# A change to a kernel

A Trainium2 kernel in Tile. Each change is traced through the code before it is run; then its result is given, and at the end why.

## The inputs

The reference program's inputs, by name, type and shape:

~~~text
L0_attn_a_x: float32 [4, 512, 256]
L0_attn_a_qkv_w: float32 [16, 48]
L0_attn_a_conv_w0: float32 [8, 1, 3, 3]
L0_attn_a_conv_b0: float32 [8]
L0_attn_a_conv_w1: float32 [8, 1, 3, 3]
L0_attn_a_conv_b1: float32 [8]
L0_attn_a_proj_w: float32 [16, 16]
L0_attn_a_proj_b: float32 [16]
L0_attn_a_ln_w: float32 [16]
L0_attn_a_ln_b: float32 [16]
L0_attn_b_w_qkv: float32 [768, 256]
L0_attn_b_b_qkv: float32 [768]
L0_ffn_gate_W_packed: int32 [2048, 128]
L0_ffn_gate_scales: float32 [2048, 8]
L0_ffn_up_W_packed: int32 [2048, 128]
L0_ffn_up_scales: float32 [2048, 8]
L0_ffn_down_W_packed: int32 [256, 1024]
L0_ffn_down_scales: float32 [256, 64]
~~~

## The kernel

This version passes the check below. Parts that the changes do not touch are left out, as marked.

~~~python
from contextlib import ExitStack
import numpy as np
import concourse.bass as bass
import concourse.tile as tile
from concourse import mybir
from concourse.masks import make_identity
from concourse._compat import with_exitstack
F32 = mybir.dt.float32
F16 = mybir.dt.float16
I32 = mybir.dt.int32
AF = mybir.ActivationFunctionType
ALU = mybir.AluOpType
AX = mybir.AxisListType
P = 128
B, H, W = 4, 512, 256
C = 16
HEADS, HD = 16, 16
MLP = 2048
NH = MLP // P
EPS = 1e-5
MASK = -1e30
def bcast(ap, axis, n):
    shape = list(ap.shape)
    shape.insert(axis, n)
    return ap.unsqueeze(axis).broadcast_to(shape)
# ... lines 26 to 51 left out
):
    nc = tc.nc
    PE_ONLY = {mybir.EngineType.PE}
    const = ctx.enter_context(tc.tile_pool(name="const", bufs=1, side="left"))
    wpool = ctx.enter_context(tc.tile_pool(name="wffn", bufs=1, side="left"))
    dram = ctx.enter_context(tc.tile_pool(name="dram", bufs=2, space=bass.MemoryType.DRAM))
    side = ctx.enter_context(tc.tile_pool(name="ps2", bufs=2, space=bass.MemoryType.PSUM))
    single = ctx.enter_context(tc.tile_pool(name="ps1", bufs=1, space=bass.MemoryType.PSUM))
    fbank = ctx.enter_context(tc.tile_pool(name="ps3", bufs=3, space=bass.MemoryType.PSUM))
    def pair(name):
        return side.tile([P, 2, 512], F32, tag="pair", name=name)
    def one(name):
        return single.tile([P, 512], F32, tag="one", name=name)
    ident = const.tile([P, P], F32, name="ident")
    make_identity(nc, ident)
    mhalf = const.tile([P, 8], F32, name="mhalf")
    nc.vector.memset(mhalf, -0.5)
    X = [const.tile([P, 4, W], F32, name=f"X{b}") for b in range(B)]
    Wf = {
        name: [[wpool.tile([P, 512], F32, name=f"{name}{par}_{q}") for q in range(4)] for par in range(2)]
        for name in ("g", "u", "d")
    }
    def inv_root(dst, var, scale=1.0):
        n = dst.shape[-1]
        nc.gpsimd.tensor_scalar(dst, var, scale, EPS, ALU.mult, ALU.add)
        nc.gpsimd.tensor_tensor(dst, dst, mhalf[:, 0:n], ALU.pow)
    def newton_root(y, var, t, scale):
        nc.vector.tensor_scalar(var, var, scale, EPS, ALU.mult, ALU.add)
        nc.vector.tensor_scalar(t.bitcast(I32), var.bitcast(I32), 1, None, ALU.logical_shift_right)
        nc.vector.tensor_scalar(y.bitcast(I32), t.bitcast(I32), -1.0, float(0x5F3759DF), ALU.mult, ALU.add)
        for _ in range(3):
            nc.vector.tensor_tensor(t, y, y, ALU.mult)
            nc.vector.scalar_tensor_tensor(t, t, -0.5, var, ALU.mult, ALU.mult)
            nc.vector.scalar_tensor_tensor(y, t, 1.5, y, ALU.add, ALU.mult)
    def window_consts(aw):
        c = {}
        wrep = aw.tile([P, 48], F32, name="wrep")
        nc.scalar.dma_start(out=wrep, in_=qkv_w.unsqueeze(0).broadcast_to([8, C, 48]))
        prep = aw.tile([P, C], F32, name="prep")
        nc.scalar.dma_start(out=prep, in_=proj_w.unsqueeze(0).broadcast_to([8, C, C]))
        sh = aw.tile([P, 3, 8], F32, name="sh")
        nc.scalar.dma_start(out=sh, in_=shift)
        cw = aw.tile([P, 2, 3, 3, 8], F32, name="cw")
        for k, src in enumerate((conv_w0, conv_w1)):
            nc.scalar.dma_start(
                out=cw[:, k].rearrange("p a b c -> p (a b c)"), in_=src.broadcast_to([P, 72])
            )
        lnw = aw.tile([P, C], F32, name="lnw")
        nc.gpsimd.dma_start(out=lnw, in_=ln_w.broadcast_to([P, C]))
        lnb = aw.tile([P, 4], F32, name="lnb")
        for c4 in range(4):
            nc.gpsimd.dma_start(
                out=lnb[32 * c4 : 32 * c4 + 32, :],
                in_=ln_b.rearrange("o (i c) -> o i c", c=4)[:, :, c4].broadcast_to([32, 4]),
            )
        cbcol = aw.tile([C, 1], F32, name="cbcol")
        for k in range(2):
            nc.gpsimd.dma_start(
                out=cbcol[8 * k : 8 * k + 8, :], in_=conv_b[:, 64 * k : 64 * k + 8].rearrange("o c -> c o")
            )
        pbrow = aw.tile([1, C], F32, name="pbrow")
        nc.gpsimd.dma_start(out=pbrow, in_=proj_b)
        ones = aw.tile([C, P], F32, name="ones")
        nc.vector.memset(ones, 1.0)
        halves = aw.tile([P, 64, 2], F32, name="halves")
        iv = ident.rearrange("p (n t) -> p n t", t=2)
        nc.vector.tensor_tensor(halves[:, :, 0], iv[:, :, 0], iv[:, :, 1], ALU.add)
        nc.vector.tensor_scalar(halves[:, :, 0], halves[:, :, 0], 0.5, None, ALU.mult)
        nc.vector.tensor_copy(halves[:, :, 1], halves[:, :, 0])
        c.update(lnb=lnb, halves=halves.rearrange("p n t -> p (n t)"))
        yield c
        bw = aw.tile([P, 7, 8, 8], F32, name="bw")
        groups = wrep.rearrange("p (g d) -> p g d", d=8)
        for g0, g1, dst in ((0, 4, bw[:, 0:4].rearrange("p g d j -> p g j d")), (4, 6, bw[:, 4:6])):
            nc.vector.tensor_tensor(
                dst, bcast(bcast(sh[:, 1, :], 1, g1 - g0), 3, 8), bcast(groups[:, g0:g1], 2, 8), ALU.mult
            )
        wc = aw.tile([P, 2, 3, 8], F32, name="wc")
        nc.vector.tensor_tensor(wc[:, 0], cw[:, 0, 1, :, :], bcast(wrep[:, 32:40], 1, 3), ALU.mult)
        nc.vector.tensor_tensor(wc[:, 1], cw[:, 1, :, 1, :], bcast(wrep[:, 40:48], 1, 3), ALU.mult)
        def spread(dst, mask, w8):
            nc.vector.tensor_tensor(dst, bcast(mask, 2, 8), bcast(w8, 1, 8), ALU.mult)
        spread(bw[:, 6], sh[:, 1, :], wc[:, 0, 1, :])
        for t in (0, 2):
            near = aw.tile([P, 8, 8], F32, name=f"near{t}")
            spread(near, sh[:, t, :], wc[:, 0, t, :])
            nc.vector.tensor_tensor(bw[:, 6], bw[:, 6], near, ALU.add)
        taps = aw.tile([P, 3, 8, 8], F32, name="taps")
        for t in range(3):
            spread(taps[:, t], sh[:, 1, :], wc[:, 1, 2 - t, :])
        c.update(bw=bw.rearrange("p g j d -> p (g j d)"), taps=taps.rearrange("p t j d -> p (t j d)"))
        yield c
        pm = aw.tile([P, 1], F32, name="pm")
        nc.vector.tensor_reduce(pm, prep, AX.X, ALU.add)
        nc.vector.tensor_scalar(pm, pm, 1.0 / C, None, ALU.mult)
        nc.vector.tensor_scalar(prep, prep, pm, None, ALU.subtract)
        pw = aw.tile([P, 8, C], F32, name="pw")
        nc.vector.tensor_tensor(
            pw.rearrange("p j (c i) -> p j c i", c=4),
            bcast(bcast(sh[:, 1, :], 2, 4), 3, 4),
            bcast(prep.rearrange("p (i c) -> p c i", c=4), 1, 8),
            ALU.mult,
        )
        bm = aw.tile([1, 1], F32, name="bm")
        nc.vector.tensor_reduce(bm, pbrow, AX.X, ALU.add)
        nc.vector.tensor_scalar(bm, bm, 1.0 / C, None, ALU.mult)
        nc.vector.tensor_scalar(pbrow, pbrow, bm, None, ALU.subtract)
        cbm = aw.tile([C, P], F32, name="cbm")
        nc.vector.tensor_scalar(cbm, ones, cbcol, None, ALU.mult)
        ps = one("pbp")
        nc.tensor.matmul(ps[:, 0:C], cbm, prep[0:C, :], start=True, stop=False)
        nc.tensor.matmul(ps[:, 0:C], ones[0:1, :], pbrow, start=False, stop=True)
        pb = aw.tile([P, C], F32, name="pb")
        nc.vector.tensor_copy(pb.rearrange("p (c i) -> p c i", c=4), ps[:, 0:C].rearrange("p (i c) -> p c i", c=4))
        lnp = aw.tile([P, C], F32, name="lnp")
        nc.vector.tensor_copy(lnp.rearrange("p (c i) -> p c i", c=4), lnw.rearrange("p (i c) -> p c i", c=4))
        c.update(lnw=lnp, pb=pb, pw=pw.rearrange("p j c -> p (j c)"))
        yield c
    def window_load(a2, b, eng=None, after=None):
        xa = a2.tile([P, 8, P], F32, tag="xa", name=f"xa{b}")
        for s in range(8):
            ins = (nc.sync if s % 2 == 0 else eng or nc.sync).dma_start(
                out=xa[:, s, :],
                in_=x[b].rearrange("(i s r) (h w) -> s i (r h) w", s=8, r=4, h=2)[s],
            )
            if after:
                queue_behind(ins, after)
        return xa
    def rows_load(b):
        nc.sync.dma_start(out=X[b], in_=x[b].rearrange("(i p) w -> p i w", p=P))
    def window_front(a1, a2, c, b, y, state):
        mv = a1.tile([P, 8, 2], F32, tag="mv", name=f"mva{b}")
        for s in range(8):
            st = a2.tile([P, 6], F32, tag="st", name=f"sta{b}_{s}")
            nc.vector.bn_stats(st, y[:, s, :])
            nc.vector.bn_aggr(mv[:, s, :], st)
        yield 3.5
        ps = one(f"pm{b}")
        mm = ps[:, 0:16].rearrange("p (s t) -> p s t", t=2)
        nc.tensor.matmul(ps[:, 0:16], c["halves"], mv.rearrange("p s t -> p (s t)"), start=True, stop=True)
        mean = a1.tile([P, 8], F32, tag="mean", name=f"mean{b}")
        nc.vector.tensor_scalar(mean, mm[:, :, 0], -1.0, None, ALU.mult)
        off = a1.tile([P, 8], F32, tag="off", name=f"off{b}")
        nc.vector.tensor_tensor(off, mv[:, :, 0], mean, ALU.add)
        nc.vector.tensor_tensor(off, off, off, ALU.mult)
        nc.vector.tensor_tensor(off, off, mm[:, :, 1], ALU.add)
        rs = a1.tile([P, 8], F32, tag="rs", name=f"rsa{b}")
        inv_root(rs, off)
        nc.vector.tensor_tensor(mean, mean, rs, ALU.mult)
        for s in range(8):
            nc.scalar.activation(
                y[:, s, :], y[:, s, :], AF.Identity, bias=mean[:, s : s + 1], scale=rs[:, s : s + 1]
            )
        yield 5.5
        yield 3.0
        if b > 1:
            yield 3.0
        ps = pair(f"yTp{b}")
        for s in range(8):
            nc.tensor.transpose(ps[:, s // 4, (s % 4) * P : (s % 4 + 1) * P], y[:, s, :], ident)
        yT = a1.tile([P, 8, P], F32, tag="yT", name=f"yT{b}")
        nc.scalar.copy(yT.rearrange("p s q -> p (s q)"), ps.rearrange("p a q -> p (a q)"))
        yield 1.5
        T = a2.tile([P, 8, 8, 8, 8], F32, tag="T", name=f"T{b}")
        lp = one(f"lepe{b}")
        for u in range(4):
            ps = pair(f"qkv{b}_{u}")
            for a in range(2):
                s = 2 * u + a
                nc.tensor.matmul(ps[:, a, 0:448], yT[:, s, :], c["bw"], start=True, stop=True)
                t0, t1 = (1 if s == 0 else 0), (2 if s == 7 else 3)
                nc.tensor.matmul(
                    lp[:, (s - 1 + t0) * 64 : (s - 1 + t1) * 64],
                    yT[:, s, :],
                    c["taps"][:, t0 * 64 : t1 * 64],
                    start=s == 0,
                    stop=s == 7,
                    skip_group_check=True,
                )
            nc.scalar.copy(
                T[:, 0:7, 2 * u : 2 * u + 2].rearrange("p g a j d -> p g a (j d)"),
                ps[:, :, 0:448].rearrange("p a (g e) -> p g a e", g=7),
            )
            yield 0.5
        nc.scalar.copy(T[:, 7].rearrange("p s j d -> p (s j d)"), lp)
        state[b] = (y, T)
    def window_parts(a1, a2, c, b, state):
        y, T = state[b]
        att = a1.tile([P, 8, 8, C], F32, tag="att", name=f"att{b}")
        state[b] = (y, att)
        tmp, got, es = {}, {}, {}
        def half(hf):
            return slice(4 * hf, 4 * hf + 4)
        def flat(t):
            return t.rearrange("p a b c -> p (a b c)")
        def bank(kind, br):
            if (kind, br) not in got:
                got[kind, br] = fbank.tile([P, 512], F32, tag="ps", name=f"{kind}{b}_{br}")
            return got[kind, br]
        def pile(dst, parts):
            for n, part in enumerate(parts):
                nc.tensor.matmul(dst, ident, part, start=n == 0, stop=n == len(parts) - 1)
        def fold(part, dst, last):
            for n in (4, 2):
                nc.vector.tensor_tensor(part(0, n), part(0, n), part(n, 2 * n), ALU.add)
            if last is None:
                nc.vector.tensor_tensor(dst, part(0, 1), part(1, 2), ALU.add)
            else:
                nc.vector.tensor_tensor(part(0, 1), part(0, 1), part(1, 2), ALU.add)
                nc.vector.tensor_tensor(dst, part(0, 1), last, ALU.add)
        def products(br, hf):
            t = a1.tile([P, 4, 8, 64], F32, tag="tmp", bufs=2, name=f"tq{b}_{br}_{hf}")
            if br == 0:
                ins = nc.vector.tensor_tensor(
                    t.rearrange("p s d (k q) -> p (s d) k q", k=8),
                    bcast(T[:, 0, half(hf)].rearrange("p s d q -> p (s d) q"), 2, 8),
                    bcast(T[:, 2, half(hf)].rearrange("p s d k -> p (s d) k"), 3, 8),
                    ALU.mult,
                )
                tmp["s", br, hf] = lambda d0, d1: t[:, :, d0:d1]
            else:
                ins = nc.vector.tensor_tensor(
                    t,
                    bcast(flat(T[:, 1]), 1, 4),
                    bcast(T[:, 3, half(hf)].rearrange("p k d j -> p k (d j)"), 2, 8),
                    ALU.mult,
                )
                tmp["s", br, hf] = lambda d0, d1: t.rearrange("p k s e -> p (k s) e")[:, :, 8 * d0 : 8 * d1]
            return ins
        def scores_here(br, hf):
            if hf == 0:
                got["sc", br] = a1.tile([P, 8, 64], F32, tag="sc", name=f"sc{b}_{br}")
            dst = got["sc", br][:, half(hf)]
            if br == 0:
                dst = dst.unsqueeze(2)
            else:
                dst = dst.rearrange("p k (s j) -> p (k s) j", j=8)
            fold(tmp["s", br, hf], dst, None)
        def scores_piled(br, hf):
            part = tmp["s", br, hf]
            dst = bank("sc", br)[:, 256 * hf : 256 * hf + 256]
            pile(dst, [part(d, d + 1) if br else part(d, d + 1)[:, :, 0] for d in range(8)])
            if hf:
                got["sc", br] = got["sc", br].rearrange("p (a n) -> p a n", a=8)
                got["piled", br] = True
        def peak(br):
            sc = got["sc", br]
            mx = a1.tile([P, 64], F32, tag="mx", name=f"mx{b}_{br}")
            sx = sc
            if ("piled", br) in got:
                sx = a1.tile([P, 8, 64], F32, tag="sc", name=f"sx{b}_{br}")
            if br == 0:
                sv, sxv = (t.rearrange("p s (k j) -> p s k j", k=8) for t in (sc, sx))
                mv = mx.rearrange("p (s j) -> p s j", j=8)
                nc.vector.tensor_reduce(mv, sv.rearrange("p s k j -> p s j k"), AX.X, ALU.max)
                nc.vector.tensor_tensor(sxv, sv, bcast(mv, 2, 8), ALU.subtract)
            else:
                nc.vector.tensor_reduce(mx, sc.rearrange("p k n -> p n k"), AX.X, ALU.max)
                nc.vector.tensor_tensor(sx, sc, bcast(mx, 1, 8), ALU.subtract)
            e = es[br] = a2.tile([P, 8, 8, 8], F32, tag="ek", name=f"ek{b}_{br}")
            nc.scalar.activation(flat(e), sx.rearrange("p a n -> p (a n)"), AF.Exp, scale=8.0 ** -0.5)
        def total_here(br):
            sm = got["sm", br] = a1.tile([P, 64], F32, tag="sm", name=f"sm{b}_{br}")
            order = "p s k j -> p s j k" if br == 0 else "p k s j -> p s j k"
            nc.vector.tensor_reduce(sm.rearrange("p (s j) -> p s j", j=8), es[br].rearrange(order), AX.X, ALU.add)
        def total_piled(br):
            got["sm", br] = one(f"sm{b}_{br}")[:, 0:64]
            pile(got["sm", br], [es[br][:, :, k] if br == 0 else es[br][:, k] for k in range(8)])
        def shares(br):
            e = es[br]
            inv = a1.tile([P, 8, 8], F32, tag="inv", name=f"inv{b}_{br}")
            nc.vector.reciprocal(inv.rearrange("p s j -> p (s j)"), got["sm", br])
            nc.vector.tensor_tensor(e, e, bcast(inv, 2, 8) if br == 0 else bcast(inv, 1, 8), ALU.mult)
        def weighted(br, hf):
            e = es[br]
            t = a1.tile([P, 4, 8, 64] if br == 0 else [P, 8, 4, 64], F32, tag="tmp", bufs=2, name=f"tv{b}_{br}_{hf}")
            if br == 0:
# ... lines 329 to 334 left out
                tmp["v", br, hf] = lambda k0, k1: t[:, :, k0:k1]
            else:
                nc.vector.tensor_tensor(
                    t.rearrange("p k s (j d) -> p k (s j) d", d=8),
# ... lines 339 to 344 left out
        def values_here(br, hf):
            dst = att[:, half(hf), :, 8 * br : 8 * br + 8]
            part = tmp["v", br, hf]
            for n in (4, 2, 1):
                nc.vector.tensor_tensor(part(0, n), part(0, n), part(n, 2 * n), ALU.add)
            nc.vector.tensor_tensor(
                dst, part(0, 1)[:, :, 0].rearrange("p s (j d) -> p s j d", d=8), T[:, 6 + br, half(hf)], ALU.add
            )
        def values_piled(br, hf):
            part = tmp["v", br, hf]
            dst = bank("va", br)[:, 256 * hf : 256 * hf + 256]
            pile(dst, [part(k, k + 1)[:, :, 0] for k in range(8)])
        def take_piled(br, hfs):
            rows = slice(4 * hfs[0], 4 * hfs[-1] + 4)
            nc.vector.tensor_tensor(
                att[:, rows, :, 8 * br : 8 * br + 8],
                bank("va", br)[:, 64 * rows.start : 64 * rows.stop].rearrange("p (s j d) -> p s j d", j=8, d=8),
                T[:, 6 + br, rows],
                ALU.add,
            )
# ... lines 365 to 368 left out
        )
    def window_middle(a1, a2, c, b, state):
        w = window_parts(a1, a2, c, b, state)
        for br in range(2):
            for hf in range(2):
                ins = w["products"](br, hf)
                if br == 0:
                    queue_behind(ins, state[b - 1, "moved"] if hf == 0 else state[f"f{b - 1}"])
                w["scores_here"](br, hf)
                yield 4.6
            w["peak"](br)
            yield 1.4
        for br in range(2):
            w["total_here"](br)
            w["shares"](br)
            yield 2.3
            for hf in range(2):
                w["weighted"](br, hf)
                w["values_here"](br, hf)
                yield 5.1
    def window_back(a1, a2, c, b, state):
        y, att = state[b]
        attf = att.rearrange("p s j c -> p s (j c)")
        zx = a1.tile([P, 4, W], F32, tag="yT", name=f"zx{b}")
        ss = a1.tile([P, 2, 32], F32, tag="ss", name=f"ss{b}")
        prs = {}
        def project(hf):
            n = f"{b}_{hf}"
            pss = pair(f"aTp{n}")
            ps = pss[:, 0, :]
            for s in range(4):
                nc.tensor.transpose(ps[:, s * P : (s + 1) * P], attf[:, 4 * hf + s], ident)
            aT = a1.tile([P, 4, P], F32, tag="aT", name=f"aT{n}")
            nc.scalar.copy(aT.rearrange("p s q -> p (s q)"), ps)
            yield 1.2
            ps = pss[:, 1, :]
            for s in range(4):
                nc.tensor.matmul(ps[:, s * P : (s + 1) * P], aT[:, s, :], c["pw"], start=True, stop=True)
            yield 0.0
            pr = prs[hf] = a2.tile([P, 32, C], F32, tag="pr", name=f"pr{n}")
            nc.vector.tensor_tensor(pr, ps.rearrange("p (n c) -> p n c", c=C), bcast(c["pb"], 1, 32), ALU.add)
            sq = a2.tile([P, 32, C], F32, tag="sq", name=f"sqa{n}")
            nc.scalar.activation(sq, pr, AF.Square)
            nc.vector.tensor_tensor(pr, pr, bcast(c["lnw"], 1, 32), ALU.mult)
            nc.vector.tensor_reduce(ss[:, hf], sq, AX.X, ALU.add)
            yield 1.8
        def turn():
            root = a1.tile([P, 2, 64], F32, tag="root", name=f"root{b}")
            newton_root(root[:, 0], ss.rearrange("p a n -> p (a n)"), root[:, 1], 1.0 / C)
            zs = []
            for hf in range(2):
                pr = prs[hf]
                nc.vector.tensor_tensor(pr, pr, bcast(root[:, 0, 32 * hf : 32 * hf + 32], 2, C), ALU.mult)
                z = a2.tile([P, 8, C, 4], F32, tag="sq", name=f"z{b}_{hf}")
                nc.vector.tensor_tensor(
                    z.rearrange("p j (c i) s -> p s j c i", c=4),
                    pr.rearrange("p (s j) (c i) -> p s j c i", s=4, c=4),
                    y[:, 4 * hf : 4 * hf + 4].rearrange("p s (j i c) -> p s j c i", j=8, c=4),
                    ALU.add,
                )
                zs.append(z)
            state[b, "z"] = zs
            yield 5.0
        def move():
            zd = dram.tile([4, 16, 16, 128], F32, tag="zd", name=f"zd{b}")
            pss = [pair(f"zT{b}_{k}") for k in range(2)]
            zss = [a1.tile([64, 8, 2, 64], F32, tag=("zs", "att")[k], name=f"zs{k}_{b}") for k in range(2)]
            copies = (nc.scalar.copy, nc.vector.tensor_copy)
            for hf in range(2):
                z = state[b, "z"][hf]
                for k in range(2):
                    at = slice(64 * k, 64 * k + 64)
                    for j in range(8):
                        nc.tensor.transpose(
                            pss[k][0:64, hf, 64 * j : 64 * j + 64],
                            z[at, j].rearrange("p c s -> p (c s)"),
                            ident[at, at],
                        )
                    ins = copies[k](
                        zss[k][:, :, hf].rearrange("q n (t j) -> q j n t", j=8),
                        pss[k][0:64, hf, :].rearrange("q (j n t) -> q j n t", j=8, n=8),
                    )
            state[b, "moved"] = ins.ins.name
            for k in range(2):
                nc.sync.dma_start(
                    out=zd.rearrange("c m n e -> (c m) (n e)")[:, 1024 * k : 1024 * k + 1024],
                    in_=zss[k].rearrange("q n h e -> q (n h e)"),
                )
            for c4 in range(4):
                ins = nc.sync.dma_start(
                    out=zx[32 * c4 : 32 * c4 + 32].rearrange("n i (s e) -> n (i s) e", s=4),
                    in_=zd[c4].rearrange("m n (h e) -> (n h) m e", h=2),
                )
            state[b, "sent"] = ins.ins.name
        def add():
            for i in range(4):
                ins = nc.vector.scalar_tensor_tensor(
                    X[b][:, i, :], zx[:, i, :], c["lnb"][:, i : i + 1], X[b][:, i, :], ALU.add, ALU.add
                )
            state["due"] = ins.ins.name
        return project, turn, move, add
    def dequant(take, temp):
        mats = {"g": (gate_p, gate_s), "u": (up_p, up_s), "d": (down_p, down_s)}
        for at, n in enumerate(("g0", "u0", "g1", "u1", "d0", "d1", "g2", "u2", "g3", "u3", "d2", "d3")):
# ... lines 473 to 479 left out
            w = temp.tile([P, 512], I32, tag="dw", name=f"dw{n}")
# ... lines 481 to 493 left out
    def norm_rows(pool, b, name, out, first=4.5):
        xb = X[b]
        mv = pool.tile([P, 4, 2], F32, tag="mv", name=f"mv_{name}")
        for i in range(4):
            st = pool.tile([P, 6], F32, tag="st", name=f"st_{name}_{i}")
            nc.vector.bn_stats(st, xb[:, i, :])
            nc.vector.bn_aggr(mv[:, i, :], st)
        rs = pool.tile([P, 4], F32, tag="rs", name=f"rs_{name}")
        inv_root(rs, mv[:, :, 1])
        xT = pool.tile([P, 2, 512], F32, tag="xT", name=f"xT_{name}", bufs=3)
        ps = pair(f"xTp_{name}")
        for i in range(4):
            xn = pool.tile([P, 2, P], F32, tag="xn", name=f"xn_{name}_{i}", bufs=4)
            ins = nc.vector.tensor_scalar(
                xn,
                xb[:, i, :].rearrange("p (j par) -> p par j", par=2),
                mv[:, i, 0:1],
                rs[:, i : i + 1],
                ALU.subtract,
                ALU.mult,
            )
            state[name] = ins.ins.name
            yield first if i == 0 else 0.6
            for par in range(2):
                nc.tensor.transpose(ps[:, par, i * P : (i + 1) * P], xn[:, par, :], ident)
        nc.scalar.copy(xT, ps)
        out.append(xT)
        yield 1.3
    def behind_due(ins):
        if "due" in state:
            queue_behind(ins, state["due"])
    def ffn(pool, ipool, b, xT, name, tanh, last):
        for half in range(2):
            inter = []
            for n in range(8 * half, 8 * half + 8):
                q, o = n // 4, (n % 4) * P
                pg = fbank.tile([P, 512], F32, tag="ps", name=f"pg_{name}_{n}")
                for par in range(2):
                    nc.tensor.matmul(
                        pg, Wf["g"][par][q][:, o : o + P], xT[:, par, :], start=par == 0, stop=par == 1
                    )
                gs = pool.tile([P, 512], F32, tag="gs", name=f"gs_{name}_{n}")
                if tanh:
                    nc.scalar.copy(gs, pg)
                    g2 = pool.tile([P, 512], F32, tag="g2", name=f"g2_{name}_{n}")
                    nc.scalar.activation(g2, gs, AF.Square, scale=0.044715 ** 0.5)
                    nc.vector.scalar_tensor_tensor(g2, g2, 1.0, gs, ALU.add, ALU.mult)
                    nc.scalar.activation(g2, g2, AF.Tanh, scale=0.7978845608028654)
                else:
                    nc.scalar.activation(gs, pg, AF.Gelu_apprx_tanh)
                yield
                pu = fbank.tile([P, 512], F32, tag="ps", name=f"pu_{name}_{n}")
                for par in range(2):
                    nc.tensor.matmul(
                        pu, Wf["u"][par][q][:, o : o + P], xT[:, par, :], start=par == 0, stop=par == 1
                    )
                it = ipool.tile([P, 512], F32, tag="it", name=f"it_{name}_{n}")
                if tanh:
                    gu = pool.tile([P, 512], F32, tag="gu", name=f"gu_{name}_{n}")
                    nc.vector.scalar_tensor_tensor(gu, pu, 0.5, gs, ALU.mult, ALU.mult)
                    nc.vector.scalar_tensor_tensor(it, g2, 1.0, gu, ALU.add, ALU.mult)
                else:
                    behind_due(nc.vector.tensor_tensor(it, pu, gs, ALU.mult))
                inter.append(it)
                yield
            for i in range(4):
                po = fbank.tile([P, 512], F32, tag="ps", name=f"po_{name}_{half}_{i}")
# ... lines 561 to 575 left out
    def causal_consts(bc, c):
        wqk_t = bc.tile([P, 2, 2, HEADS, HD], F32, name="wqk_t")
        wv_t = bc.tile([P, 2, 256], F32, name="wv_t")
        nc.sync.dma_start(out=wv_t, in_=wv)
        bv_t = bc.tile([P, 256], F32, name="bv_t")
        nc.scalar.dma_start(out=bv_t, in_=bv.broadcast_to([P, 256]))
        bias_t = bc.tile([P, 512], F32, name="bias_t")
        rt = bc.tile([P, 4, 4, 32], F32, name="rt")
        mask = bc.tile([P, 512], F32, name="mask")
        queue_behind(nc.vector.memset(mask, 0.0), state["f3"])
        nc.gpsimd.affine_select(
            out=mask[:, 384:512], in_=mask[:, 384:512], pattern=[[-1, P]], compare_op=ALU.is_ge,
            fill=MASK, base=0, channel_multiplier=1,
        )
        sq = bc.tile([P, 4, HEADS, 32], F32, name="sq")
        queue_behind(nc.vector.memset(sq, 0.0), state["f3"])
        sk = [bc.tile([P, HEADS, 32], F32, name=f"sk{i}") for i in range(2)]
# ... lines 593 to 595 left out
        V = bc.tile([P, 4, HEADS, 32], F32, name="V")
        queue_behind(nc.vector.memset(V, 0.0), state["f3"])
        nc.vector.memset(V[:, :, :, HD : HD + 1], 1.0)
        with tc.tile_pool(name="prep", bufs=1, side="left") as prep_pool:
            rows = prep_pool.tile([32, 4, 512], F32, name="rope_rows")
            nc.sync.dma_start(out=rows, in_=rope[0:32])
            brow = prep_pool.tile([1, 2, HEADS, HD], F32, name="brow")
            for kind in range(2):
                for g in range(4):
                    (nc.sync if kind == 0 else nc.scalar).dma_start(
                        out=brow[:, kind, 4 * g : 4 * g + 4, :],
                        in_=bqk[:, 2 * kind, g : g + 1].rearrange("(h r) o -> o h r", h=4)[:, :, 0:HD],
                    )
            raw = []
            for kind in range(2):
                w = prep_pool.tile([P, 2, HEADS, 32], F32, name=f"wraw{kind}")
                (nc.sync if kind == 0 else nc.scalar).dma_start(
                    out=w.rearrange("p a h d -> p a (h d)"), in_=wqk[:, 2 * kind]
                )
                raw.append(w)
            one_row = prep_pool.tile([1, P], F32, name="one_row")
# ... lines 617 to 619 left out
            yield 6
            ps = one("ropeT")
            for kind in range(4):
                for i in range(4):
# ... lines 624 to 629 left out
            yield 1
            ps = one("biasT")
            nc.tensor.matmul(ps, one_row, brow.rearrange("p k h d -> p (k h d)"), start=True, stop=True)
            nc.vector.tensor_copy(bias_t, ps)
        c.update(wqk=wqk_t, wv=wv_t, bv=bv_t, bias=bias_t, rt=rt, mask=mask, sq=sq, sk=sk, V=V)
    def causal_attention(b1, b2, b4, c, b, xT):
        sq, sk, v, rt = c["sq"], c["sk"], c["V"], c["rt"]
        qT = b1.tile([P, 4, 512], F32, tag="qT", name=f"qT{b}")
        kT = b1.tile([P, 4, 512], F32, tag="kT", name=f"kT{b}")
        def project(i):
            ps = pair(f"qkv_b{b}_{i}")
            rows = slice(i * P, (i + 1) * P)
            for par in range(2):
                nc.tensor.matmul(
                    ps[:, 0, :], xT[:, par, rows], c["wqk"][:, :, par], start=par == 0, stop=par == 1
                )
            for par in range(2):
                nc.tensor.matmul(
                    ps[:, 1, 0:256], xT[:, par, rows], c["wv"][:, par, :], start=par == 0, stop=par == 1
                )
            qb = b2.tile([P, 2, HEADS, HD], F32, tag="qb", name=f"qb{b}_{i}")
            nc.vector.tensor_tensor(qb.rearrange("p k h d -> p (k h d)"), ps[:, 0, :], c["bias"], ALU.add)
            nc.vector.tensor_tensor(
                v[:, i, :, 0:HD],
                ps[:, 1, 0:256].rearrange("p (h d) -> p h d", d=HD),
                c["bv"].rearrange("p (h d) -> p h d", d=HD),
                ALU.add,
            )
            for kind, dst in ((0, sq[:, i]), (1, sk[i % 2])):
                cos, sin = rt[:, 2 * kind, i, 0:HD], rt[:, 2 * kind + 1, i, 0:HD]
                turned = b4.tile([P, HEADS, 2, 8], F32, tag="turned", name=f"turned{b}_{i}_{kind}")
                for half in range(2):
                    nc.gpsimd.tensor_tensor(
                        turned[:, :, half],
                        qb[:, kind, :, 8 - 8 * half : 16 - 8 * half],
                        bcast(sin[:, 8 * half : 8 * half + 8], 1, HEADS),
                        ALU.mult,
                    )
                straight = b2.tile([P, HEADS, HD], F32, tag="straight", name=f"straight{b}_{i}_{kind}")
                nc.vector.tensor_tensor(straight, qb[:, kind], bcast(cos, 1, HEADS), ALU.mult)
                nc.vector.tensor_tensor(
                    dst[:, :, 0:HD], straight, turned.rearrange("p h a d -> p h (a d)"), ALU.add
                )
        def turn(i):
            rows = slice(i * P, (i + 1) * P)
            ps = pair(f"qkT{b}_{i}")
            for kind, src in ((0, sq[:, i]), (1, sk[i % 2])):
                flat = src.rearrange("p h d -> p (h d)")
                for g in range(4):
                    nc.tensor.transpose(ps[:, kind, g * P : (g + 1) * P], flat[:, g * P : (g + 1) * P], ident)
            nc.scalar.copy(qT[:, :, rows], ps[:, 0, :].rearrange("p (g q) -> p g q", g=4))
            nc.scalar.copy(kT[:, :, rows], ps[:, 1, :].rearrange("p (g q) -> p g q", g=4))
# ... lines 682 to 689 left out
        def maxima(g, tiles):
            pss = [pair(f"s{b}_{tiles[0]}_{g}_{k}") for k in range(2)]
            at = 0
            places = []
# ... lines 694 to 706 left out
            for hl in range(4):
                for i, at, n in places:
                    h = 4 * g + hl
                    junk = b2.tile([P, 512], F32, tag="junk", name=f"junk{b}_{i}_{h}")
# ... lines 711 to 720 left out
        def again(g):
            ps = pair(f"qmT{b}_{g}")[:, 0, :]
            for i in range(4):
                nc.tensor.transpose(
                    ps[:, i * P : (i + 1) * P], sq[:, i, 4 * g : 4 * g + 4].rearrange("p h d -> p (h d)"), ident
                )
            nc.scalar.copy(qT[:, g, :], ps)
        es = {}
        def weights(g, tiles):
            pss = [pair(f"sT{b}_{g}_{tiles[0]}_{k}") for k in range(2)]
            at = 0
            for kt in tiles:
# ... lines 733 to 743 left out
            for k in range(2):
                e = b4.tile([P, 2, 512], F32, tag="e", name=f"e{b}_{g}_{tiles[0]}_{k}")
                nc.scalar.activation(e[:, :, 0:at], pss[k][:, :, 0:at], AF.Exp)
                nd = len(tiles)
                diag = e.rearrange("p a (t q) -> p a t q", t=2)[:, :, 0:nd, 0:P]
                nc.gpsimd.affine_select(
                    out=diag, in_=diag, pattern=[[0, 2], [0, nd], [1, P]],
                    compare_op=ALU.is_ge, fill=0.0, base=0, channel_multiplier=-1,
# ... lines 752 to 757 left out
        def values(g, tiles):
            if tiles[0] == 0:
                outs[g] = one(f"o{b}_{g}")
            for kt in tiles:
                n = 512 - kt * P
# ... lines 763 to 765 left out
                    nc.tensor.matmul(
                        outs[g][h0 : h0 + 32, kt * P : 512],
                        v[:, kt, 4 * g + hl, :],
                        e[:, hl % 2, at : at + n],
                        start=kt == 0,
                        stop=kt == 3,
                    )
            if tiles[-1] == 3:
                oT = b2.tile([P, 512], F32, tag="oT", name=f"oT{b}_{g}")
                nc.vector.tensor_copy(oT, outs[g])
                outs[g] = oT
        def finish(g):
            ps = pair(f"ob{b}_{g}")[:, 0, :]
            for i in range(4):
                nc.tensor.transpose(ps[:, i * P : (i + 1) * P], outs[g][:, i * P : (i + 1) * P], ident)
            got = ps.rearrange("p (i h d) -> p i h d", i=4, h=4)
            inv = b2.tile([P, 4, 4], F32, tag="inv", name=f"inv{b}_{g}")
            nc.vector.reciprocal(inv, got[:, :, :, HD])
            o = b2.tile([P, 4, 4, HD], F32, tag="o", name=f"on{b}_{g}")
            for i in range(4):
                nc.vector.tensor_tensor(o[:, i], got[:, i, :, 0:HD], bcast(inv[:, i], 2, HD), ALU.mult)
            xg = X[b][:, :, g * 64 : (g + 1) * 64]
            nc.gpsimd.tensor_tensor(xg, xg, o.rearrange("p i h d -> p i (h d)"), ALU.add)
        by_query = (((0, 1), 4.1), ((2,), 2.9), ((3,), 3.5))
        by_key = (((0,), 1.7), ((1,), 1.4), ((2, 3), 1.4))
        for tiles, us in by_query:
            maxima(0, tiles)
            yield us
        again(0)
        yield 0.9
        for g in range(4):
            for k in range(3):
                if g < 3:
                    maxima(g + 1, by_query[k][0])
                    yield by_query[k][1]
                weights(g, by_key[k][0])
                if k:
                    values(g, by_key[k - 1][0])
                yield by_key[k][1]
            if g < 3:
                again(g + 1)
            values(g, by_key[2][0])
            yield 1.2
            finish(g)
        yield 2.5
    def weave(main, work, share):
        with tc.manual_schedule(engines=PE_ONLY):
            owed = 0.0
            for w in work:
                owed += w * share
                while owed >= 1.72:
                    owed -= 1.72
                    next(main, None)
            for _ in main:
                pass
    def queue_behind(ins, name):
        tc.add_manual_dep(
            ins.ins, name,
            mybir.DependencyInfo(mybir.DependencyClass.NoSync, mybir.DependencyReason.DATA),
            reason="issue order",
        )
    def last_on(engine):
        return next(i for i in reversed(nc.cur_bb.bb.instructions) if i.engine == engine)
    def drain(work):
        for _ in work:
            pass
    def scaled(work, by):
        for w in work:
            yield w * by
    def along(work, other):
        for w in work:
            yield w + next(other, 0.0)
        for w in other:
            yield w
    def between(work, other):
        for w in work:
            yield w
            next(other, None)
        yield from other
    got, state = [], {}
    with ExitStack() as left:
        aw = left.enter_context(tc.tile_pool(name="aw", bufs=1, side="left"))
        a1 = left.enter_context(tc.tile_pool(name="a1", bufs=1, side="left"))
        a2 = left.enter_context(tc.tile_pool(name="a2", bufs=2, side="left"))
        f1 = ctx.enter_context(tc.tile_pool(name="f1", bufs=2, side="right"))
        i1 = ctx.enter_context(tc.tile_pool(name="i1", bufs=10, side="right"))
        def take(dt, name, early, k):
            pool, tag = (i1, "it") if early else (f1, ("g2", "gu")[k])
            return pool.tile([P, 512], dt, tag=tag, name=name)
        xa = window_load(a2, 0, nc.scalar)
        made = window_consts(aw)
        words = dequant(take, a1)
        with tc.manual_schedule(engines={mybir.EngineType.PE, mybir.EngineType.DVE}):
            wconst = next(made)
            front = window_front(a1, a2, wconst, 0, xa, state)
            next(front)
            next(front)
            next(made)
            next(words)
            next(words)
            next(front)
            next(front)
            rows_load(0)
            drain(front)
            y1 = window_load(a2, 1)
            rows_load(1)
            w = window_parts(a1, a2, wconst, 0, state)
            w["products"](0, 0)
            w["scores_piled"](0, 0)
            w["products"](0, 1)
            w["scores_piled"](0, 1)
            next(made)
            next(words)
            w["products"](1, 0)
            w["scores_piled"](1, 0)
            w["peak"](0)
            w["total_piled"](0)
            w["products"](1, 1)
            w["scores_piled"](1, 1)
            w["shares"](0)
            w["weighted"](0, 0)
            w["values_piled"](0, 0)
            w["peak"](1)
            w["total_piled"](1)
            w["weighted"](0, 1)
            w["values_piled"](0, 1)
            w["shares"](1)
            w["weighted"](1, 0)
            w["values_piled"](1, 0)
            w["take_piled"](0, (0, 1))
            w["weighted"](1, 1)
            w["take_piled"](1, (0,))
            project, turn, move, add = window_back(a1, a2, wconst, 0, state)
            first, second = project(0), project(1)
            next(first)
            w["values_here"](1, 1)
            next(first)
            next(second)
            next(first)
            next(second)
            next(second)
            drain(turn())
            move()
            after = [last_on(mybir.EngineType.SP)]
            next(words)
            next(words)
            add()
            drain(norm_rows(f1, 0, "f0", got))
            del state["due"]
        after += [last_on(eng) for eng in (mybir.EngineType.DVE, mybir.EngineType.Activation)]
        for ins in after:
            left.enter_context(tc.issue_after(ins))
        def beside_window(b):
            middle = window_middle(a1, a2, wconst, b, state)
            other = iter(())
            if b == 1:
                yield from scaled(window_front(a1, a2, wconst, 1, y1, state), 0.6)
                middle = along(middle, words)
            if b + 1 < B:
                xa = window_load(a2, b + 1, None, state[b - 1, "sent"])
                other = window_front(a1, a2, wconst, b + 1, xa, state)
                rows_load(b + 1)
            yield from between(scaled(middle, 0.6 if b == 1 else 1.15), other)
            project, turn, move, add = window_back(a1, a2, wconst, b, state)
            for hf in range(2):
                yield from project(hf)
            yield from turn()
            move()
            yield 8.0
            add()
            yield from norm_rows(f1, b, f"f{b}", got, 7.5)
            del state["due"]
        for b in range(3):
            weave(ffn(f1, i1, b, got[b], f"f{b}", False, False), beside_window(b + 1), 1.0)
    bc = ctx.enter_context(tc.tile_pool(name="bc", bufs=1, side="left"))
    cc, got2, mine, mem = {}, [], [], {}
    def beside_causal(b):
        if b == 0:
            yield from causal_consts(bc, cc)
            mem["b1"] = ctx.enter_context(tc.tile_pool(name="b1", bufs=1, side="left"))
            mem["b2"] = ctx.enter_context(tc.tile_pool(name="b2", bufs=2, side="left"))
            mem["b4"] = ctx.enter_context(tc.tile_pool(name="b4", bufs=4, side="left"))
            yield from norm_rows(f1, b, f"b{b}", mine)
        yield from causal_attention(mem["b1"], mem["b2"], mem["b4"], cc, b, mine[b])
        yield from norm_rows(f1, b, f"s{b}", got2)
        if b + 1 < B:
            yield from norm_rows(f1, b + 1, f"b{b + 1}", mine, 0.6)
    weave(ffn(f1, i1, 3, got[3], "f3", True, False), beside_causal(0), 0.85)
    for b in range(3):
        weave(ffn(f1, i1, b, got2[b], f"s{b}", True, True), beside_causal(b + 1), 0.9)
    weave(ffn(f1, i1, 3, got2[3], "s3", False, True), iter(()), 1.0)
def _constants():
    p = np.arange(P)[:, None, None] // C
    t = np.arange(3)[None, :, None]
    j = np.arange(8)[None, None, :]
    shift = (p == j + t - 1).astype(np.float32)
    inv = (1.0 / 10000.0 ** (np.arange(0, HD, 2, dtype=np.float32) / np.float32(HD))).astype(np.float32)
    ang = np.arange(H, dtype=np.float32)[None, :] * inv[:, None]
    cos, sin = np.cos(ang).astype(np.float32), np.sin(ang).astype(np.float32)
    rope = np.zeros((4, 32, 4, H), np.float32)
    norm = np.float32(0.25)
    for half, sign in ((0, -1.0), (1, 1.0)):
        d = slice(8 * half, 8 * half + 8)
        rope[:, d, 2] = cos
        rope[:, d, 3] = np.float32(sign) * sin
        rope[:, d, 0] = norm * cos
        rope[:, d, 1] = np.float32(sign) * norm * sin
    return shift, rope.reshape(P, 4, H)
def _lay_out(inp):
    asc = np.ascontiguousarray
    got = {n[3:]: np.asarray(v) for n, v in inp.items()}
    w = got["attn_b_w_qkv"].reshape(HEADS, 3, HD, W)
    bias = got["attn_b_b_qkv"].reshape(HEADS, 3, HD)
    turn = np.r_[8:16, 0:8]
    wqk = np.zeros((4, HEADS, 32, W), np.float32)
    bqk = np.zeros((4, HEADS, 32), np.float32)
    for kind in range(2):
        wqk[2 * kind, :, :HD] = w[:, kind]
        wqk[2 * kind + 1, :, :HD] = w[:, kind][:, turn]
        bqk[2 * kind, :, :HD] = bias[:, kind]
        bqk[2 * kind + 1, :, :HD] = bias[:, kind][:, turn]
    wqk = wqk.reshape(4, HEADS * 32, P, 2).transpose(2, 0, 3, 1)
    bqk = bqk.reshape(4, 4, P).transpose(2, 0, 1)
    wv = w[:, 2].reshape(HEADS * HD, P, 2).transpose(1, 2, 0)
    bv = bias[:, 2].reshape(1, HEADS * HD)
    def hidden(a):
        return asc(a.reshape(8, P, 2, -1).transpose(3, 0, 2, 1).reshape(-1, MLP))
    conv_b = np.concatenate([np.tile(got["attn_a_conv_b0"], 8), np.tile(got["attn_a_conv_b1"], 8)])
    return {
        "x": asc(got["attn_a_x"]),
        "qkv_w": asc(got["attn_a_qkv_w"]),
        "conv_w0": asc(got["attn_a_conv_w0"].transpose(1, 2, 3, 0).reshape(1, 72)),
        "conv_w1": asc(got["attn_a_conv_w1"].transpose(1, 2, 3, 0).reshape(1, 72)),
        "conv_b": asc(conv_b.reshape(1, P)),
        "proj_w": asc(got["attn_a_proj_w"]),
        "proj_b": asc(got["attn_a_proj_b"].reshape(1, C)),
        "ln_w": asc(got["attn_a_ln_w"].reshape(1, C)),
        "ln_b": asc(got["attn_a_ln_b"].reshape(1, C)),
        "wqk": asc(wqk),
        "bqk": asc(bqk),
        "wv": asc(wv),
        "bv": asc(bv),
        "gate_p": hidden(got["ffn_gate_W_packed"]),
        "gate_s": hidden(got["ffn_gate_scales"]),
        "up_p": hidden(got["ffn_up_W_packed"]),
        "up_s": hidden(got["ffn_up_scales"]),
        "down_p": asc(got["ffn_down_W_packed"].T.reshape(8, P, W).transpose(1, 0, 2).reshape(P, MLP)),
        "down_s": asc(got["ffn_down_scales"].T.reshape(8, 8, W).transpose(1, 0, 2).reshape(8, MLP)),
    }
def kernel(**inputs):
    import concourse.bacc as _bacc
    import concourse.tile as _tile
    from concourse import mybir as _mybir
    from concourse.bass_utils import run_bass_kernel_spmd as _run
    laid = _lay_out(inputs)
    laid["shift"], laid["rope"] = _constants()
    nc = _bacc.Bacc("TRN2", target_bir_lowering=False, num_devices=1)
    arrays, args = {}, []
    for name, a in laid.items():
        arrays[f"in_{name}_dram"] = a
        args.append(nc.dram_tensor(f"in_{name}_dram", a.shape, _mybir.dt.from_np(a.dtype), kind="ExternalInput").ap())
    args.append(nc.dram_tensor("out_0_dram", (B, H, W), _mybir.dt.float32, kind="ExternalOutput").ap())
    with _tile.TileContext(nc) as tc:
        hybrid_kernel(tc, *args)
    r = _run(nc, [arrays], core_ids=[0])
    return r.results[0]["out_0_dram"]
~~~

## The check

Each version is built for the chip and then run in the instruction-level simulator with its race detector on. The run must end, and the outputs must be finite and agree with the reference within bounds. A version can fail by a data race, a semaphore race, a deadlock, NaN or inf, wrong values, a read of memory that it has not written, or a refusal by the build. The simulator fills memory that was never written with NaN and refuses most reads of bytes that still belong to an earlier tile. Tile gives a tile its slot at its first write; tiles of one tag take their slots in the order in which the code first writes them, while other ready work may be reordered; a deadlock over slots is found when the kernel is built. The race detector takes semaphore waits and drains, with what follows from them, as order. Queue order serves between TensorE's matmuls and transposes, except in the row-tile case below; on another engine it does not order a compute instruction's write after an earlier compute instruction's read, whatever the distance. It also counts as data races, when nothing orders them, two engines on one PSUM bank and 32-partition quadrant, reads included; two matmuls from different row tiles of one tiling mode into one bank and quadrant; and two Pool instructions in which different Q7 cores both read or both write the same 16 partitions, the cores being counted from each operand's start partition. A wait on an engine's compute instruction covers its earlier compute instructions. Most reads of SBUF or PSUM bytes last written under another tensor's name are refused, padding included.

## Change 1, to the kernel above

~~~diff
--- before.py
+++ after.py
@@ -197,7 +197,7 @@
         nc.vector.tensor_tensor(off, off, mm[:, :, 1], ALU.add)
         rs = a1.tile([P, 8], F32, tag="rs", name=f"rsa{b}")
         inv_root(rs, off)
-        nc.vector.tensor_tensor(mean, mean, rs, ALU.mult)
+        (nc.gpsimd if b == 1 else nc.vector).tensor_tensor(mean, mean, rs, ALU.mult)
         for s in range(8):
             nc.scalar.activation(
                 y[:, s, :], y[:, s, :], AF.Identity, bias=mean[:, s : s + 1], scale=rs[:, s : s + 1]
@@ -209,7 +209,10 @@
         ps = pair(f"yTp{b}")
         for s in range(8):
             nc.tensor.transpose(ps[:, s // 4, (s % 4) * P : (s % 4 + 1) * P], y[:, s, :], ident)
-        yT = a1.tile([P, 8, P], F32, tag="yT", name=f"yT{b}")
+        if b == 1:
+            yT = f1.tile([P, 8, P], F32, tag="xT", name=f"yT{b}", bufs=3)
+        else:
+            yT = a1.tile([P, 8, P], F32, tag="yT", name=f"yT{b}")
         nc.scalar.copy(yT.rearrange("p s q -> p (s q)"), ps.rearrange("p a q -> p (a q)"))
         yield 1.5
         T = a2.tile([P, 8, 8, 8, 8], F32, tag="T", name=f"T{b}")
@@ -865,9 +868,10 @@
             next(words)
             next(front)
             next(front)
+            next(words)
             rows_load(0)
             drain(front)
-            y1 = window_load(a2, 1)
+            ahead = window_front(a1, a2, wconst, 1, window_load(a2, 1), state)
             rows_load(1)
             w = window_parts(a1, a2, wconst, 0, state)
             w["products"](0, 0)
@@ -875,19 +879,20 @@
             w["products"](0, 1)
             w["scores_piled"](0, 1)
             next(made)
-            next(words)
             w["products"](1, 0)
             w["scores_piled"](1, 0)
             w["peak"](0)
             w["total_piled"](0)
             w["products"](1, 1)
             w["scores_piled"](1, 1)
+            next(ahead)
             w["shares"](0)
             w["weighted"](0, 0)
             w["values_piled"](0, 0)
             w["peak"](1)
             w["total_piled"](1)
             w["weighted"](0, 1)
+            next(ahead)
             w["values_piled"](0, 1)
             w["shares"](1)
             w["weighted"](1, 0)
@@ -904,8 +909,11 @@
             next(first)
             next(second)
             next(second)
+            for _ in range(4):
+                next(ahead)
             drain(turn())
             move()
+            drain(ahead)
             after = [last_on(mybir.EngineType.SP)]
             next(words)
             next(words)
@@ -919,13 +927,12 @@
             middle = window_middle(a1, a2, wconst, b, state)
             other = iter(())
             if b == 1:
-                yield from scaled(window_front(a1, a2, wconst, 1, y1, state), 0.6)
                 middle = along(middle, words)
             if b + 1 < B:
                 xa = window_load(a2, b + 1, None, state[b - 1, "sent"])
                 other = window_front(a1, a2, wconst, b + 1, xa, state)
                 rows_load(b + 1)
-            yield from between(scaled(middle, 0.6 if b == 1 else 1.15), other)
+            yield from between(scaled(middle, 0.85 if b == 1 else 1.15), other)
             project, turn, move, add = window_back(a1, a2, wconst, b, state)
             for hf in range(2):
                 yield from project(hf)
~~~

### Trace

1. The diff, hunk by hunk.
 - `window_front`, scale of the mean: for b == 1 the in-place `mean * rs` runs on Pool. It touches `mean1` and `rsa1`, [128, 8] F32 in SBUF.
 - `window_front`, `yT`: for b == 1 the tile comes from `f1`, tag "xT", bufs=3, instead of `a1`, tag "yT".
 - First schedule hunk: one `next(words)` moves ahead of `rows_load(0)`. `y1` becomes `ahead`, a `window_front` generator for b = 1 over `window_load(a2, 1)`.
 - Second schedule hunk: the old `next(words)` goes. One `next(ahead)` is added after `scores_piled(1, 1)` and one after `weighted(0, 1)`.
 - Third: four `next(ahead)` before `drain(turn())`, and `drain(ahead)` after `move()`. They touch "one", "pair", "T" and the "xT" slot.
 - Fourth: `beside_window(1)` loses its own front, and a pacing factor changes from 0.6 to 0.85.

2. Pool multiply. `inv_root` writes `rs` with a Pool `tensor_tensor`. The new operation reads `rs` and `mean`, all in SBUF, and none of it in PSUM, so Pool may take it. `mean` is written on DVE by `nc.vector.tensor_scalar(mean, mm[:, :, 0], -1.0, ...)`, and `off` reads it on DVE before the multiply. Could Pool overwrite `mean` under that read, or read `rs` early? Both are dependencies between tracked tile accesses, and Tile supplies the waits. All operands start at partition 0, so each Q7 core serves its own 16 partitions. The ScalarE activations that read `mean` and `rs` follow by data dependence. This place closes.

3. `yT1` in `f1`. [128, 8, 128] F32 is 4096 bytes per partition, and `xT` as [P, 2, 512] F32 is 4096 bytes too. The tag keeps three slots and its size. Is a slot available? Before `yT1` nothing in the block has written an "xT" tile. `xT_f0` comes later, in `norm_rows(f1, 0, ...)`. `yT1` is written in full by `nc.scalar.copy(yT..., ps...)` from eight transposes covering both 512-column halves of `yTp1`, then read by the bw and taps matmuls. It is not the tile `zx0` takes under tag "yT". Closed by the full copy.

4. What each `next(ahead)` runs, for b = 1. The yields are 3.5, 5.5, 3.0, 1.5, then four of 0.5; `if b > 1` is false.
 - next 1: eight pairs of `bn_stats`/`bn_aggr` into `mva1`.
 - next 2: `ps = one("pm1")`, the `halves` matmul, `mean`, `off` three times, `inv_root`, the Pool multiply and eight activations.
 - next 3: nothing.
 - next 4: `yTp1`, eight transposes and the copy into `yT1`.
 - next 5 and 6: u = 0 and 1 of the qkv loop, with `lepe1` opened at u = 0.
 - `drain(ahead)`: u = 2 and 3, the copy of `lp` and `state[1] = (y, T)`.

5. next 1 sits after `scores_piled(1, 1)`. `mva1` takes the only "mv" slot of `a1`. The last reader of `mva0` is `off` of window 0, long before on DVE. The `st` tiles rotate over two slots with each reader following at once. No wait points forward.

6. next 2 and the PSUM tag "one". `single` has bufs=1, and `one` always uses `tag="one"`. So `pm0`, `lepe0`, `pbp`, `sm0_0`, `sm0_1`, `pm1` and `lepe1` share one slot. The sequence of first writes and last reads in the code is:
 - `pm0` and `lepe0`: finished by `drain(front)`.
 - `pbp`: written and copied to `pb` inside the third `next(made)`.
 - `sm0_0`: written in `total_piled(0)`, read by `nc.vector.reciprocal(..., got["sm", br])` in `shares(0)`. next 1 falls between them but opens no "one" tile.
 - `sm0_1`: written in `total_piled(1)` by eight matmuls, read by the reciprocal in `shares(1)`.
 - `pm1`: first written in next 2.
 The new order is `total_piled(1)`, `weighted(0, 1)`, `next(ahead)`, `values_piled(0, 1)`, `shares(1)`. Does `pm1` ask for the slot while `sm0_1` still holds it? It does: the reciprocal that ends `sm0_1` is traced after next 2. The release of a tile depends on all its accessors, so the `halves` matmul has to wait for that reciprocal.

7. Can the reciprocal run ahead of the wait? The block is under `tc.manual_schedule(engines={mybir.EngineType.PE, mybir.EngineType.DVE})`, so DVE work keeps the written order. Next 2 puts `nc.vector.tensor_scalar(mean, mm[:, :, 0], -1.0, None, ALU.mult)` on DVE before `shares(1)`, and `mm` is a view of `pm1`. The chain is:
 - the `pm1` matmul on PE waits for the slot of `sm0_1`;
 - that slot waits for the reciprocal of `shares(1)` on DVE;
 - the reciprocal stands behind `mean1` in the DVE order;
 - `mean1` reads what the `pm1` matmul writes.
 The cycle has no exit. Is there another "one" slot, or an SBUF copy of the sums? `total_piled` stores `one(...)[:, 0:64]` itself, and the pool is opened with `bufs=1`. Neither exists. Was this wait harmless in the old order? There `pm1` was first written in `beside_window(1)`, long after `shares(1)`.

8. The other uses of "one" by `ahead`. `lepe1` opens at next 5 and closes in `drain(ahead)`. Between them lie `turn()` and `move()`, which use SBUF, DRAM and "pair", never `one`. The `norm_rows` call comes after the drain. No second cycle here.

9. "pair" has two slots. `aTp0_0` and `aTp0_1` are both open during `project`, and the last `next(second)` traces the DVE read of the second one before next 4 asks for `yTp1`. `yTp1` ends with its ScalarE copy, and `qkv1_0` and `qkv1_1` with theirs, before `move()` takes both slots for `zT0_0` and `zT0_1`. `qkv1_2` then follows the copies traced in `move()`. All these waits point backwards.

10. "T" has two slots in `a2`, for `T0` and `T1`, and "xa" has two for windows 0 and 1. `state[1]` is set by `drain(ahead)` before `beside_window(1)` iterates `window_middle`, whose body is lazy. The `queue_behind` names `state[0, "moved"]` and `state["f0"]` are both set in the block.

11. `next(words)` moves earlier. The body of `dequant` is left out in part, so its slots cannot be followed; the finding in step 7 does not use them. The changed pacing factor alters only the interleaving.

12. Weighing. The SBUF moves in steps 2, 3 and 5 close on tracked dependencies and slot sizes. The cycle in step 7 is certain on every schedule, since PE and DVE are both held to the written order and "one" has a single slot. It would be met while the kernel is being built, before any value is computed. The forecast is a slot deadlock between the `pm1` matmul and the `shares(1)` reciprocal.

Verdict before the run: it deadlocks (chance of passing: 4 in 100).

### Result

The version deadlocked.

~~~text
DeadlockException: Deadlock detected!
Tile pm1_437 (needed by I-438, InstMatmult from kernel.py::191) is waiting for a slot of tag 'one' of pool 'ps1' (bufs=1); all of that tag's slots are held by sm0_1_426.
If the tiles on a line above must be live at the same time, raise bufs= for their tag or give some of them another tag.
  line 1035, in kernel: with _tile.TileContext(nc) as tc:
~~~

## Trying a fix

Steps 6 and 7 found this fault. The message's pm1_437, needed by I-438, is the `halves` matmul of next 2; sm0_1_426 holds the sole "ps1" slot until the reciprocal of `shares(1)`. That reciprocal must be traced before next 2.

~~~diff
--- before.py
+++ after.py
@@ -893,7 +893,7 @@
             w["total_piled"](1)
             w["weighted"](0, 1)
-            next(ahead)
             w["values_piled"](0, 1)
             w["shares"](1)
+            next(ahead)
             w["weighted"](1, 0)
             w["values_piled"](1, 0)
~~~

With next 2 after `shares(1)`, the reciprocal precedes `mean1` on DVE, so the slot of `sm0_1` is freed by earlier work and `lepe1` later follows the reads of `pm1`. The count of `next(ahead)` stays at six and no space is added. What remains is a fault the build stopped short of: the "pair" rotation around `move()`, the Pool multiply, or the earlier `next(words)`, whose body is left out. The printed waits all point backwards, so a pass is likely. Chance of passing: 84 in 100.

The patched version passed the check.

The run confirms that next 2 behind `shares(1)` ends the deadlock and that nothing the check tests stood behind it; the patched version was not run on a chip. The patch cures the fault. It gives up the place of next 2 ahead of `values_piled(0, 1)` and `shares(1)`. "must be traced before next 2" is too strong: by the printed code, next 2 between `shares(0)` and `total_piled(1)` also breaks the cycle; that order was not run.

## Why change 1 failed

The rule follows from `bufs=1` and `tc.manual_schedule`: where a tag has one slot and an engine keeps the written order, a last reader of the old tile on that engine must not be written behind an operation on the same engine that needs the new tile. Before the change the front of window 1 ran in `beside_window(1)`, after `shares(1)`, so its request for the slot came when the sums had been read.

On a chip. The build stops while the instructions are being ordered, so no program exists and nothing reaches a chip.

The trace in hindsight. The forecast of the trace named the real cause; steps 6 and 7 decided it, and both hold.

Step 11 left the slots of `dequant` open because most of its lines are left out. The patched version keeps the earlier `next(words)`, the `yT1` slot in `f1` and the Pool multiply. Its run supports steps 2, 3, 8, 9 and 10 as far as the simulator goes, though no run tested these hunks one by one.

To carry over. When a generator is advanced earlier inside a block whose engine order is fixed, list for each tag the tiles live at that point. Where they fill all its slots, as one tile does with bufs=1, check that a slot comes free without a wait, by data or by an engine's fixed order, for an operation that needs the new tile.
